# A change to a kernel

A Trainium2 kernel in raw Bass. Each change is traced through the code before it is run; then its result is given, and at the end why.

## The inputs

From the reference program:

~~~python
kernel_name = 'mk_seq_postln_d1_jaxref_r4_dfec09'
_drawn_inputs = setup_inputs
def setup_inputs(seed: int=0):
    np.random.seed(seed)
    _w = jnp.asarray
    def _L0_attn_setup():
        import jax, jax.numpy as jnp
        import numpy as np
        B, T, C = (4, 512, 256)
        NUM_HEADS = 16
        OUT_DIM = 256
        HEAD_DIM = OUT_DIM // NUM_HEADS
        key = jax.random.key(seed)
        kx, kk, kq, kv, kp = jax.random.split(key, 5)
        return {'x': jax.random.normal(kx, (B, T, C), dtype=jnp.float32), 'W_key': jax.random.normal(kk, (OUT_DIM, C), dtype=jnp.float32), 'W_query': jax.random.normal(kq, (OUT_DIM, C), dtype=jnp.float32), 'W_value': jax.random.normal(kv, (OUT_DIM, C), dtype=jnp.float32), 'W_proj': jax.random.normal(kp, (OUT_DIM, OUT_DIM), dtype=jnp.float32)}
    _L0_attn_in = _L0_attn_setup()
    def _L0_ffn_setup():
        import jax, jax.numpy as jnp
        import numpy as np
        DIM = 256
        NUM_EXPERTS = 8
        HIDDEN = 1024
        CAP_FACTOR = 2.0
        B, S = (4, 512)
        key = jax.random.key(seed)
        ks = jax.random.split(key, 6)
        scale_r = 1.0 / np.sqrt(DIM)
        scale_1 = 1.0 / np.sqrt(DIM)
        scale_2 = 1.0 / np.sqrt(HIDDEN)
        return {'x': jax.random.normal(ks[0], (B, S, DIM), dtype=jnp.float32), 'router_w': jax.random.uniform(ks[1], (NUM_EXPERTS, DIM), jnp.float32, -scale_r, scale_r), 'w1': jax.random.uniform(ks[2], (NUM_EXPERTS, DIM, HIDDEN), jnp.float32, -scale_1, scale_1), 'b1': jax.random.uniform(ks[3], (NUM_EXPERTS, HIDDEN), jnp.float32, -scale_1, scale_1), 'w2': jax.random.uniform(ks[4], (NUM_EXPERTS, HIDDEN, DIM), jnp.float32, -scale_2, scale_2), 'b2': jax.random.uniform(ks[5], (NUM_EXPERTS, DIM), jnp.float32, -scale_2, scale_2)}
    _L0_ffn_in = _L0_ffn_setup()
    _d = {'L0_attn_x': _L0_attn_in['x'], 'L0_attn_W_key': _L0_attn_in['W_key'], 'L0_attn_W_query': _L0_attn_in['W_query'], 'L0_attn_W_value': _L0_attn_in['W_value'], 'L0_attn_W_proj': _L0_attn_in['W_proj'], 'L0_ffn_router_w': _L0_ffn_in['router_w'], 'L0_ffn_w1': _L0_ffn_in['w1'], 'L0_ffn_b1': _L0_ffn_in['b1'], 'L0_ffn_w2': _L0_ffn_in['w2'], 'L0_ffn_b2': _L0_ffn_in['b2']}
    _x0 = _d['L0_attn_x']
    _d['L0_attn_x'] = jax.random.normal(jax.random.fold_in(jax.random.key(seed), 1), (8, 512, 256), dtype=_x0.dtype)
    del _x0
    return _d
def setup_inputs(seed=0):
    import zlib
    import numpy as np
    out = dict(_drawn_inputs(seed))
    spreads = {}
    factors = {'L0_ffn_b1': 8.0, 'L0_ffn_b2': 8.0}
    for name, (base, spread) in spreads.items():
        noise = np.random.default_rng([zlib.crc32(name.encode()), seed]).standard_normal(out[name].shape)
        drawn = base * np.exp(spread * noise) if base else spread * noise
        out[name] = jnp.asarray(drawn.astype(out[name].dtype))
    for name, factor in factors.items():
        out[name] = (out[name] * factor).astype(out[name].dtype)
    return out
~~~

## The kernel

This version passes the check below. Parts that the changes do not touch are left out, as marked.

~~~python
import numpy as np
import concourse.bass as bass
from concourse import mybir
from contextlib import ExitStack
F32 = mybir.dt.float32
F32R = mybir.dt.float32r
BF16 = mybir.dt.bfloat16
I32 = mybir.dt.int32
U32 = mybir.dt.uint32
ALU = mybir.AluOpType
ACT = mybir.ActivationFunctionType
AX = mybir.AxisListType
P = 128
B, T, C = 8, 512, 256
H, D = 16, 16
E, HID = 8, 1024
CAP = int(T * 2.0 / E) + 1
KC = C // P
TT = T // P
KH = HID // P
PAIRS = H // 2
GROUPS = H // 4
# ... lines 23 to 33 left out
ST_UNITS = (((0, 0, 0),), ((0, 1, 0), (0, 3, 384)), ((0, 2, 0), (1, 2, 256)), ((1, 0, 0),), ((1, 1, 0), (1, 3, 384)))
UP = len(ST_UNITS)
ST_AT = {(h, kb): (u, c) for u, unit in enumerate(ST_UNITS) for h, kb, c in unit}
# ... lines 37 to 41 left out
ST_RING, N_RING, PT_RING = 3, 2, 4
STAGES = (
    (0, 0, "res", 0, 0), (0, 0, "stack", 1, 1), (0, 2, "qk", 2, 0), (0, 6, "qk", 2, 1), (0, 8, "onorm", -1, 2),
    (1, 1, "onorm", -1, 3), (1, 3, "ot", -1, 0), (1, 4, "ot", -1, 1), (1, 6, "qk", 2, 2), (1, 8, "proj", -1, 0),
    (1, 9, "proj", -1, 1),
    (2, 0, "stack", 2, 0), (2, 1, "onorm", 0, 0), (2, 2, "qk", 2, 3), (2, 4, "v", 2, 0), (2, 6, "x1", -1, 0),
    (2, 7, "v", 2, 1), (2, 9, "x1t", -1, 0),
# ... lines 49 to 57 stand in the diff
            nat_b, nat_0 = (i + 2, 0) if g == 3 else (i + 1, (g + 1) * N_QUARTER)
            for k in range(10):
                if 0 <= i < B:
                    yield "st", i, (2 * g) * UP + k
                if 0 <= nat_b < B:
                    for n in range(N_QUARTER * k // 10, N_QUARTER * (k + 1) // 10):
                        yield "nat", nat_b, nat_0 + n
                group = i * GROUPS + g - 1
                if k in AV_PLACES and 0 <= group < B * GROUPS:
                    yield "av", group, AV_PLACES.index(k)
# ... lines 68 to 76 stand in the diff
        return ctx.enter_context(nc.psum_tensor(name, shape, dt))
    def sem(name):
        return ctx.enter_context(nc.semaphore(name))
# ... lines 80 to 82 left out
    rw = sb("rw", [P, KC, E], F32)
# ... lines 84 to 110 left out
    lg = sb("lg", [P, TT, E], F32)
    lge = sb("lge", [P, TT, E], F32)
# ... lines 113 to 115 left out
    st_ps = [pb(f"st_ps{n}", [P, T]) for n in range(ST_RING)]
    n_ps = [pb(f"n_ps{n}", [P, T]) for n in range(N_RING)]
    av_ps = pb("av_ps", [P, T])
# ... lines 119 to 124 stand in the diff
    consts = sem("consts")
    dve_step = sem("dve_step")
    xt_in = sem("xt_in")
# ... lines 128 to 145 left out
    dve_ready = sem("dve_ready")
    dve_free = sem("dve_free")
    var_ready = sem("var_ready")
    rstd_ready = sem("rstd_ready")
    x1_ready = sem("x1_ready")
# ... lines 151 to 156 stand in the diff
    @block.sync
    def _(sp):
        def load_xt(b):
            sp.dma_start(xt[:, :, :], xt_d[:, b * T:(b + 1) * T].rearrange("(k p) n -> p k n", p=P)).then_inc(xt_in, 16)
        load_xt(0)
        sp.dma_start(pt[:, 0, 0:3, :], wqkv_d.rearrange("(k p) n -> p k n", p=P)).then_inc(w_in, 16)
        sp.dma_start(wp[:, :, :], wp_d.rearrange("(k p) n -> p k n", p=P)).then_inc(w_in, 16)
        sp.dma_start(rw[:, :, :], rw_d.rearrange("(k p) n -> p k n", p=P)).then_inc(w_in, 16)
        for stage, b, n in steps():
            if stage == "split" and b + 1 < B:
                sp.wait_ge(x_split, b + 1)
                load_xt(b + 1)
            elif stage == "res":
                if b >= 2:
                    sp.wait_ge(x1_out, 32 * (b - 1))
                    sp.wait_ge(act_ready, act_no[("x1t", b - 2, 1)] + 1)
                sp.dma_start(res[:, b % 2, :, :], x_d[b * T:(b + 1) * T, :].rearrange("(t p) n -> p t n", p=P)).then_inc(res_in[b % 2], 16)
            elif stage == "qk":
                tile, which, half_ = 4 * b + n, n % 2, n // 2
                sp.wait_ge(qk_first, tile + 1)
                sp.wait_ge(qk_rest, tile + 1)
                if b >= 2:
                    sp.wait_ge(stack_in[half_][b % 2], 16 * (len(K_RUNS) + len(Q_RUNS)) * (b // 2))
                for part in range(3):
                    dst = part_d[which, b % 2, part, :, 8 * half_:8 * half_ + 8, :]
                    sp.dma_start(dst.rearrange("d h n -> h d n"), parts[:, tile % 2, part, :]).then_inc(parts_out[tile % 2], 16)
            elif stage == "stack":
                for parity in range(2):
                    sp.wait_ge(parts_out[parity], 48 * (2 * b + n + 1))
                if b >= 2:
                    sp.wait_ge(st_done, ((b - 2) * PAIRS + 4 * (n + 1)) * UP)
                for which, stack, runs in ((0, qst, Q_RUNS), (1, kst, K_RUNS)):
                    for at, count, first, step in runs:
                        src = part_d[which, b % 2, first:first + 1 + step * (count - 1):max(step, 1), :, 8 * n:8 * n + 8, :]
                        if step == 0:
                            src = src.to_broadcast([count, D, 8, T])
                        sp.dma_start(stack[at * D:(at + count) * D, b % 2, 8 * n:8 * n + 8, :],
                                     src.rearrange("i d h n -> i d (h n)")).then_inc(stack_in[n][b % 2], 16)
            elif stage == "nm":
# ... lines 196 to 206 stand in the diff
        def link(ins):
            made[0] += 1
            ins.then_inc(pool_step, 1)
            pool.wait_ge(pool_step, made[0])
        link(nc.gpsimd.memset(ident[:, :], 0.0))
        link(nc.gpsimd.affine_select(out=ident[:, :], in_=ident[:, :], compare_op=ALU.not_equal, fill=1.0, base=0,
                                     pattern=[[-1, P]], channel_multiplier=1))
        nc.gpsimd.tensor_copy(ident_b[:, :], ident[:, :]).then_inc(consts, 1)
        link(nc.gpsimd.memset(tri[:, :, :], 0.0))
        nc.gpsimd.affine_select(out=tri[:, :, :], in_=tri[:, :, :], compare_op=ALU.is_ge, fill=BIG_NEG, base=0,
                                pattern=[[0, 4], [-1, P]], channel_multiplier=1).then_inc(consts, 1)
        link(nc.gpsimd.memset(half[:, :], -0.5))
        two_ones = float(np.array([0x3F803F80], np.uint32).view(np.float32)[0])
        nc.gpsimd.memset(kst[KQ:KM, :, :, :].rearrange("p a h n -> p (a h n)").bitcast(F32), two_ones).then_inc(consts, 1)
# ... lines 221 to 226 stand in the diff
                pair, u = n // UP, n % UP
                tiles = [c // P for _, _, c in ST_UNITS[u]]
                x = pt[:, (b * PAIRS + pair) % PT_RING, u, :].rearrange("p (j q) -> p j q", q=P)
                x = x[:, tiles[0]:tiles[-1] + 1:max(1, tiles[-1] - tiles[0]), :]
                nc.gpsimd.affine_select(out=x, in_=x, compare_op=ALU.is_ge, fill=0.0, base=0,
                                        pattern=[[0, len(tiles)], [1, P]], channel_multiplier=-1).then_inc(masked, 1)
            elif stage == "qk":
# ... lines 234 to 240 left out
                link(nc.gpsimd.tensor_tensor(qk_r[:, :], qk_f[:, tile % 2, :], parts[:, tile % 2, 0, :], ALU.subtract))
                link(nc.gpsimd.tensor_tensor(parts[:, tile % 2, 1, :], qk_f[:, tile % 2, :], parts[:, tile % 2, 0, :], ALU.subtract))
                nc.gpsimd.tensor_tensor(parts[:, tile % 2, 2, :], qk_r[:, :], parts[:, tile % 2, 1, :], ALU.subtract).then_inc(qk_rest, 1)
            elif stage == "split":
                pool.wait_ge(x_hi, b + 1)
                nc.gpsimd.tensor_tensor(xt_lo[:, :, :], xt[:, :, :], xt_hi[:, :, :].bitcast(F32), ALU.subtract).then_inc(x_split, 1)
            elif stage == "x1":
# ... lines 248 to 250 left out
    def _(act):
        for stage, b, n in steps():
# ... lines 253 to 261 left out
            elif stage == "split":
# ... lines 263 to 266 left out
                nc.scalar.activation(xt_hi[:, :, :], xt[:, :, :], ACT.Copy).then_inc(x_hi, 1)
            elif stage == "av" and n == 3:
                act.wait_ge(av_done, b + 1)
                if b >= 2:
                    last = ("onorm", (b - 2) // GROUPS, (b - 2) % GROUPS)
                    act.wait_ge(dve_ready, dve_no[last] + 1)
                nc.scalar.activation(av_sb[:, b % 2, :], av_ps[:, :], ACT.Copy).then_inc(av_out, 1)
            elif stage == "qk":
# ... lines 275 to 278 left out
                nc.scalar.activation(parts[:, tile % 2, 0, :], act_ps[:, :], ACT.Copy).then_inc(qk_first, 1)
                nc.scalar.activation(qk_f[:, tile % 2, :], act_ps[:, :], ACT.Copy).then_inc(act_free, 1)
            elif stage == "v":
# ... lines 282 to 285 left out
                src = act_ps[:, :].rearrange("p (t h d) -> p t h d", t=2, h=H)
# ... lines 287 to 289 left out
            elif stage == "nm":
                if b >= 1:
                    act.wait_ge(rows_in, 48 * b)
                nc.scalar.activation(nmt[:, :], nm_ps[0:3 * H, 0:T], ACT.Copy).then_inc(act_free, 1)
            elif stage == "ot":
                if b >= 1:
                    act.wait_ge(dve_ready, dve_no[("proj", b - 1, 1)] + 1)
                nc.scalar.activation(o_t[:, n, :], act_ps[:, :], ACT.Copy).then_inc(act_free, 1)
            elif stage == "x1t":
                if b >= 1:
                    act.wait_ge(dve_ready, dve_no[("logit", b - 1, 0)] + 1)
                nc.scalar.activation(x1t[:, n, :], act_ps[:, :], ACT.Copy).then_inc(act_free, 1)
            elif stage == "logit":
                act.wait_ge(dve_free, dve_no[(stage, b, n)] + 1)
                if b >= 1:
                    act.wait_ge(scored, b)
                nc.scalar.activation(lge[:, :, :], lg[:, :, :], ACT.Exp).then_inc(lexp, 1)
    @block.vector
    def _(dve):
        made = [0]
        def link(ins):
            made[0] += 1
            ins.then_inc(dve_step, 1)
            dve.wait_ge(dve_step, made[0])
        dve.wait_ge(w_in, 48)
        raw = pt[:, 0, 0:3, :].rearrange("p a n -> p (a n)").rearrange("p (k n) -> p k n", k=KC)
        link(nc.vector.tensor_copy(w_hi[:, :, :], raw))
        nc.vector.tensor_tensor(w_lo[:, :, :], raw, w_hi[:, :, :].bitcast(F32), ALU.subtract).then_inc(w_split, 1)
        for stage, b, n in steps():
            if stage in BY_DVE:
                dve.wait_ge(dve_ready, dve_no[(stage, b, n)] + 1)
            if stage == "nat":
# ... lines 322 to 324 left out
                src = n_ps[at % N_RING][:, 0:heads * (qb + 1) * P].rearrange("p (h k) -> p h k", h=heads)
                nc.vector.tensor_reduce(out=nmax[:, b % 2, qb, h0:h0 + heads], in_=src, axis=AX.X, op=ALU.max, negate=True).then_inc(max_done, 1)
            elif stage == "nmcut":
# ... lines 328 to 333 left out
                nc.vector.tensor_tensor(nm3[:, :, 2, :], nmax_r[:, :, :], nm3[:, :, 1, :], ALU.subtract).then_inc(nm_parts, 1)
            elif stage == "onorm":
                src = dve_ps[:, :].rearrange("p (t j v) -> p t j v", t=TT, j=4)
# ... lines 337 to 340 left out
                nc.vector.tensor_tensor(dst, src[:, :, :, 0:D], rden[:, :, :].unsqueeze(3).to_broadcast([P, TT, 4, D]), ALU.mult).then_inc(dve_free, 1)
            elif stage == "proj":
                if n == 0:
                    dve.wait_ge(res_in[b % 2], 16 * (b // 2 + 1))
                rows = res[:, b % 2, 2 * n:2 * n + 2, :].rearrange("p t c -> p (t c)")
                nc.vector.scalar_tensor_tensor(out=rows, in0=dve_ps[:, :], scalar=O_SCALE, in1=rows,
                                               op0=ALU.mult, op1=ALU.add).then_inc(dve_free, 1)
                dve.wait_ge(dve_free, dve_no[(stage, b, n)] + 1)
                for t in (2 * n, 2 * n + 1):
                    ins = nc.vector.bn_stats(stats[:, t, :], res[:, b % 2, t, :])
                    if t % 2 == 0:
                        ins.then_inc(dve_step, 1)
                        made[0] += 1
                link(ins)
                for t in (2 * n, 2 * n + 1):
                    ins = nc.vector.bn_aggr(mv[:, t, :], stats[:, t, :])
                    if t % 2 == 0:
                        ins.then_inc(dve_step, 1)
                        made[0] += 1
                link(ins)
                if n == 1:
                    nc.vector.tensor_scalar_add(ve[:, :], mv[:, :, 1], EPS).then_inc(var_ready, 1)
            elif stage == "x1":
                dve.wait_ge(rstd_ready, b + 1)
                for t in range(TT):
                    row = res[:, b % 2, t, :]
                    nc.vector.tensor_scalar(row, row, mv[:, t, 0:1], rstd[:, t:t + 1], ALU.subtract, ALU.mult).then_inc(x1_ready, 1)
            elif stage == "logit":
                src = dve_ps[:, 0:TT * E].rearrange("p (t e) -> p t e", t=TT)
                link(nc.vector.tensor_reduce(out=lmax[:, :], in_=src, axis=AX.X, op=ALU.max))
# ... lines 371 to 376 stand in the diff
                link(nc.vector.reciprocal(linv[:, :], lsum[:, :]))
                nc.vector.tensor_tensor(scores[:, :, b, :], lge[:, :, :], linv[:, :].unsqueeze(2).to_broadcast([P, TT, E]), ALU.mult).then_inc(scored, 1)
    @block.tensor
    def _(pe):
# ... lines 381 to 383 left out
        for stage, b, n in steps():
            if stage in BY_ACT and act_no[(stage, b, n)]:
                pe.wait_ge(act_free, act_no[(stage, b, n)])
            if stage in BY_DVE and dve_no[(stage, b, n)]:
                pe.wait_ge(dve_free, dve_no[(stage, b, n)])
# ... lines 389 to 400 left out
            elif stage == "nat":
# ... lines 402 to 434 left out
            elif stage == "onorm":
# ... lines 436 to 439 left out
                ins.then_inc(dve_ready, 1)
            elif stage == "qk":
                which, half_ = n % 2, n // 2
                pe.wait_ge(x_split, b + 1)
                cols = slice(which * C + half_ * P, which * C + half_ * P + P)
# ... lines 445 to 448 left out
            elif stage == "v":
                for t in range(2):
                    toks = slice((2 * n + t) * P, (2 * n + t + 1) * P)
                    for at, (w, x) in enumerate(((w_hi, xt_hi), (w_hi, xt_lo), (w_lo, xt_hi))):
# ... lines 453 to 456 left out
            elif stage == "nm":
# ... lines 458 to 461 left out
            elif stage == "ot":
                pe.wait_ge(dve_free, dve_no[("onorm", b, 3)] + 1)
                for t in range(TT):
                    ins = nc.tensor.transpose(act_ps[:, t * P:(t + 1) * P], o_nat[:, t, n * P:(n + 1) * P], ident[:, :])
                ins.then_inc(act_ready, 1)
            elif stage == "proj":
                pe.wait_ge(act_free, act_no[("ot", b, 1)] + 1)
                for t in range(2):
                    toks = slice((2 * n + t) * P, (2 * n + t + 1) * P)
                    for k in range(KC):
                        ins = nc.tensor.matmul(dve_ps[:, t * C:(t + 1) * C], o_t[:, k, toks], wp[:, k, :], start=k == 0, stop=k == KC - 1)
                ins.then_inc(dve_ready, 1)
            elif stage == "x1t":
                pe.wait_ge(x1_ready, TT * (b + 1))
# ... lines 476 to 481 stand in the diff
                    for k in range(KC):
                        ins = nc.tensor.matmul(dve_ps[:, t * E:(t + 1) * E], x1t[:, k, t * P:(t + 1) * P], rw[:, k, :],
# ... lines 484 to 532 stand in the diff
    w2_raw = sb("w2_raw", [P, KH, C], F32)
    w1_hi = sb("w1_hi", [P, 2, KC, HID], F32R)
    w1_lo = sb("w1_lo", [P, 2, KC, HID], F32R)
    w2_hi = sb("w2_hi", [P, 2, KH, C], F32R)
    w2_lo = sb("w2_lo", [P, 2, KH, C], F32R)
    tok = sb("tok", [P, TOK_RING, 3, C], F32)
    tt_hi = sb("tt_hi", [P, TOK_RING, KC, 3 * P], F32R)
    tt_lo = sb("tt_lo", [P, TOK_RING, KC, 3 * P], F32R)
    g = sb("g", [P, G_RING, 3 * P], F32)
    h_hi = sb("h_hi", [P, 2, KH, 3 * P], F32R)
    h_lo = sb("h_lo", [P, 2, KH, 3 * P], F32R)
    y = sb("y", [P, B + 1, C], F32)
# ... lines 545 to 547 left out
    ve2 = sb("ve2", [P, 2, TT], F32)
    half2 = sb("half2", [P, TT], F32)
    rstd2 = sb("rstd2", [P, 2, TT], F32)
# ... lines 551 to 564 stand in the diff
    tp_hi = sem("tp_hi")
    tp_lo = sem("tp_lo")
    h_done = sem("h_done")
    g_done = sem("g_done")
    g_hi, g_lo = sem("g_hi"), sem("g_lo")
    y_done = sem("y_done")
    y_out = sem("y_out")
    y_ready = sem("y_ready")
    added = [sem(f"added{n}") for n in range(B + 1)]
    fin_in = [sem(f"fin_in{n}") for n in range(2)]
    fin_step = sem("fin_step")
    fin_var, fin_rstd, fin_done = sem("fin_var"), sem("fin_rstd"), sem("fin_done")
    fin_out = [sem(f"fin_out{n}") for n in range(2)]
    block = ctx.enter_context(nc.Block())
# ... lines 579 to 605 stand in the diff
        for b in range(B):
            sp.wait_ge(added[b], 16 * E)
            sp.wait_ge(added[LEFT], 16 * E)
            if b >= 2:
                sp.wait_ge(fin_out[b % 2], 16 * (b // 2))
            sp.dma_start(fin[:, b % 2, :, :], acc_d[b * T:(b + 1) * T, :].rearrange("(t p) n -> p t n", p=P)).then_inc(fin_in[b % 2], 16)
            if b:
                store(b - 1)
        store(B - 1)
        for n in range(2):
# ... lines 616 to 646 stand in the diff
        for b in range(B):
            pool.wait_ge(fin_var, b + 1)
# ... lines 649 to 715 stand in the diff
                    dve.wait_ge(y_done, 3 * (q - 1))
                hi = h_hi[:, q % 2, n, 0:cols]
                nc.vector.tensor_copy(hi, g[:, at % G_RING, 0:cols]).then_inc(g_hi, 1)
# ... lines 719 to 742 stand in the diff
            for t in range(TT):
                nc.vector.bn_stats(stats2[:, t, :], fin[:, b % 2, t, :]).then_inc(fin_step, 1)
            dve.wait_ge(fin_step, 2 * TT * b + TT)
# ... lines 746 to 750 left out
            for t in range(TT):
                row = fin[:, b % 2, t, :]
                nc.vector.tensor_scalar(row, row, mv2[:, b % 2, t, 0:1], rstd2[:, b % 2, t:t + 1], ALU.subtract, ALU.mult).then_inc(fin_done, 1)
# ... lines 754 to 767 stand in the diff
                    if q:
                        pe.wait_ge(tp_lo, KC * (q - 1) + k + 1)
                    for at, j in enumerate(tiles):
                        rows = rows_of(j)
# ... lines 772 to 783 stand in the diff
                terms = [(w, x, k) for w, x in ((w1_hi, tt_hi), (w1_hi, tt_lo), (w1_lo, tt_hi)) for k in range(KC)]
                for i, (w, x, k) in enumerate(terms):
                    ins = nc.tensor.matmul(h_ps[at % H_RING][:, 0:cols], w[:, e % 2, k, units], x[:, q % TOK_RING, k, 0:cols],
                                           start=i == 0, stop=i == len(terms) - 1)
                ins.then_inc(h_done, 1)
            elif stage == "down":
                at, rows = 3 * q + n, rows_of(tiles[n])
# ... lines 791 to 797 stand in the diff
                terms = [(x, w, m) for m in range(KH) for x, w in ((h_hi, w2_hi), (h_lo, w2_hi), (h_hi, w2_lo))]
                for i, (x, w, m) in enumerate(terms):
                    ins = nc.tensor.matmul(y_ps[at % Y_RING][0:rows, 0:C], x[:, q % 2, m, toks], w[:, e % 2, m, :],
                                           start=i == 0, stop=i == len(terms) - 1)
                ins.then_inc(y_done, 1)
def build(nc, xt_d, x_d, wqkv_d, wp_d, rw_d, w1_d, b1_d, w2_d, b2_d, out_d):
# ... lines 804 to 815 stand in the diff
    from concourse.bass_utils import run_bass_kernel_spmd
    x = np.asarray(L0_attn_x).reshape(B * T, C)
    wqkv = np.concatenate([np.asarray(L0_attn_W_query).T, np.asarray(L0_attn_W_key).T, np.asarray(L0_attn_W_value).T], axis=1)
    arrays = {
# ... lines 820 to 825 left out
        "in_b1": np.asarray(L0_ffn_b1).reshape(E, KH, P).transpose(2, 0, 1).reshape(P, E * KH),
# ... lines 827 to 829 left out
    arrays = {n: np.ascontiguousarray(a) for n, a in arrays.items()}
    nc = bacc.Bacc("TRN2", target_bir_lowering=False, num_devices=1)
    args = [nc.dram_tensor(n, a.shape, mybir.dt.from_np(a.dtype), kind="ExternalInput").ap() for n, a in arrays.items()]
    out = nc.dram_tensor("out_0", (B * T, C), F32, kind="ExternalOutput").ap()
    build(nc, *args, out)
    r = run_bass_kernel_spmd(nc, [arrays], core_ids=[0])
    return r.results[0]["out_0"].reshape(B, T, C)
~~~

## The check

Each version is built for the chip and then run in the instruction-level simulator with its race detector on. The run must end, and the outputs must be finite and agree with the reference within bounds. A version can fail by a data race, a semaphore race, a deadlock, NaN or inf, wrong values, a read of memory that it has not written, or a refusal by the build. The simulator fills memory that was never written with NaN and refuses most reads of bytes that still belong to an earlier tile.

## Change 1, to the kernel above

~~~diff
--- before.py
+++ after.py
@@ -49,9 +49,11 @@
     (3, 0, "nmcut", 1, 0), (3, 1, "onorm", 0, 1), (3, 2, "nm", 1, 0), (3, 3, "x1t", -1, 1), (3, 5, "logit", -1, 0), (3, 7, "split", 3, 0),
     (3, 9, "score", -1, 0),
 )
+EARLY = 6
+ROUNDS = -(-CAP // 8)
 AV_PLACES = (4, 5, 6, 7)
 BY_ACT = ("qk", "v", "nm", "ot", "x1t")
-BY_DVE = ("onorm", "proj", "logit")
+BY_DVE = ("onorm", "proj", "logit", "pick", "picked")
 def steps():
     for i in range(-3, B + 1):
         for g in range(4):
@@ -68,9 +70,22 @@
                 for gg, kk, stage, ahead, n in STAGES:
                     if (gg, kk) == (g, k) and 0 <= i + ahead < B:
                         yield stage, i + ahead, n
+                place = 10 * g + k
+                if i == B - 1 and place == 1:
+                    yield "pick", 0, 0
+                if i == B - 1 and place >= 3 and place % 2 and (place - 3) // 2 < ROUNDS:
+                    yield "round", 0, (place - 3) // 2
+                if i == B - 1 and place == 2 * ROUNDS + 3:
+                    yield "picked", 0, 0
 def numbers(stages):
     return {x: n for n, x in enumerate(x for x in steps() if x[0] in stages)}
-def attention(nc, ctx, xt_d, x_d, wqkv_d, wp_d, rw_d, x1_d, acc_d, ident, scores):
+def pick_round(nc, link, pool, best, at, r):
+    src, eight = pool[r % 2], slice(8 * r, 8 * r + 8)
+    link(nc.vector.max(best[:, eight], src[:, :]))
+    link(nc.vector.max_index(at[:, eight], best[:, eight], src[:, :]))
+    if r + 1 < ROUNDS:
+        link(nc.vector.match_replace(pool[(r + 1) % 2][:, :], best[:, eight], src[:, :], -1.0))
+def attention(nc, ctx, xt_d, x_d, wqkv_d, wp_d, rw_d, x1_d, acc_d, ident, scores, chosen):
     def sb(name, shape, dt):
         return ctx.enter_context(nc.sbuf_tensor(name, shape, dt))
     def pb(name, shape, dt=F32):
@@ -119,6 +134,12 @@
     act_ps = pb("act_ps", [P, T])
     dve_ps = pb("dve_ps", [P, T])
     nm_ps = act_ps[:, :].bitcast(BF16)
+    early = EARLY * E
+    row_pool = [sb(f"row_pool{n}", [early, T], F32) for n in range(2)]
+    best = sb("best", [early, 8 * ROUNDS], F32)
+    best_at = sb("best_at", [early, 8 * ROUNDS], U32)
+    best_f = sb("best_f", [early, 8 * ROUNDS], F32)
+    base_i = sb("base_i", [P, EARLY, E], I32)
     w_in = sem("w_in")
     w_split = sem("w_split")
     pool_step = sem("pool_step")
@@ -151,6 +172,9 @@
     x1_out = sem("x1_out")
     lexp = sem("lexp")
     scored = sem("scored")
+    best_ready = sem("best_ready")
+    left_in = sem("left_in")
+    bases = sem("bases")
     part_d = nc.dram_tensor("part_d", [2, 2, 3, D, H, T], BF16).ap()
     act_no, dve_no = numbers(BY_ACT), numbers(BY_DVE)
     block = ctx.enter_context(nc.Block())
@@ -196,11 +220,16 @@
                 sp.wait_ge(act_free, act_no[(stage, b, n)] + 1)
                 for at in range(3):
                     sp.dma_start(qst[KQ + at:KQ + at + 1, b % 2, :, :], nmt[at * H:(at + 1) * H, :]).then_inc(rows_in, 16)
+            elif stage == "picked":
+                sp.wait_ge(best_ready, 1)
+                sp.dma_start(chosen["left_f"][0:EARLY, :], best_f[:, P:P + 1]).then_inc(left_in, 16)
+                sp.dma_start(chosen["left_gate"][0:EARLY, :], best[:, P:P + 1]).then_inc(left_in, 16)
             elif stage == "x1":
                 sp.wait_ge(x1_ready, TT * (b + 1))
                 for dst in (x1_d, acc_d):
                     sp.dma_start(dst[b * T:(b + 1) * T, :].rearrange("(t p) n -> p t n", p=P), res[:, b % 2, :, :]).then_inc(x1_out, 16)
         sp.wait_ge(x1_out, 32 * B)
+        sp.wait_ge(left_in, 32)
     @block.gpsimd
     def _(pool):
         made = [0]
@@ -221,6 +250,7 @@
         pool.wait_ge(consts, 3)
         link(nc.gpsimd.memset(vaug[:, :, :, :, D:VW], 0.0))
         nc.gpsimd.memset(vaug[:, :, :, :, D:D + 1], 1.0).then_inc(consts, 1)
+        nc.gpsimd.iota(base_i[:, :, :], pattern=[[T, EARLY], [0, E]], base=0, channel_multiplier=0).then_inc(bases, 1)
         for stage, b, n in steps():
             if stage == "st":
                 pool.wait_ge(exp_done, (b * PAIRS * UP) + n + 1)
@@ -371,6 +401,18 @@
                 if b >= 1:
                     dve.wait_ge(lexp, b)
                 nc.vector.tensor_tensor(lg[:, :, :], src, lmax[:, :].unsqueeze(2).to_broadcast([P, TT, E]), ALU.subtract).then_inc(dve_free, 1)
+            elif stage == "pick":
+                nc.vector.tensor_copy(row_pool[0][:, :], dve_ps[0:early, :]).then_inc(dve_free, 1)
+                dve.wait_ge(dve_free, dve_no[(stage, b, n)] + 1)
+            elif stage == "round":
+                pick_round(nc, link, row_pool, best, best_at, n)
+                if n == ROUNDS - 1:
+                    nc.vector.tensor_copy(best_f[:, :], best_at[:, :]).then_inc(best_ready, 1)
+            elif stage == "picked":
+                dve.wait_ge(bases, 1)
+                src = dve_ps[:, 0:2 * early].rearrange("p (a b e) -> p a b e", a=2, b=EARLY)
+                link(nc.vector.tensor_tensor(chosen["tok_no"][:, 0:EARLY, :], src[:, 0, :, :], base_i[:, :, :], ALU.add))
+                nc.vector.tensor_copy(chosen["gate"][:, 0:EARLY, :], src[:, 1, :, :]).then_inc(dve_free, 1)
             elif stage == "score":
                 dve.wait_ge(lexp, b + 1)
                 link(nc.vector.tensor_reduce(out=lsum[:, :], in_=lge[:, :, :], axis=AX.X, op=ALU.add))
@@ -476,6 +518,16 @@
                 for t in range(TT):
                     ins = nc.tensor.transpose(act_ps[:, t * P:(t + 1) * P], res[:, b % 2, t, n * P:(n + 1) * P], ident[:, :])
                 ins.then_inc(act_ready, 1)
+            elif stage == "pick":
+                pe.wait_ge(scored, EARLY)
+                for t in range(TT):
+                    ins = nc.tensor.transpose(dve_ps[0:early, t * P:(t + 1) * P],
+                                              scores[:, t, 0:EARLY, :].rearrange("p b e -> p (b e)"), ident[:, :])
+                ins.then_inc(dve_ready, 1)
+            elif stage == "picked":
+                pe.wait_ge(best_ready, 1)
+                nc.tensor.transpose(dve_ps[:, 0:early], best_f[:, 0:P], ident[0:early, 0:early])
+                nc.tensor.transpose(dve_ps[:, early:2 * early], best[:, 0:P], ident[0:early, 0:early]).then_inc(dve_ready, 1)
             elif stage == "logit":
                 pe.wait_ge(act_free, act_no[("x1t", b, 1)] + 1)
                 for t in range(TT):
@@ -484,49 +536,72 @@
                                                start=k == 0, stop=k == KC - 1)
                 ins.then_inc(dve_ready, 1)
 LEFT = B
-CHUNKS = ((0, 1, LEFT), (2, 3, 4), (5, 6, 7))
-NQ = E * len(CHUNKS)
-ROUNDS = -(-CAP // 8)
-H_RING, Y_RING, TOK_RING, G_RING = 3, 3, 3, 3
-def chunk(q):
-    tiles = CHUNKS[q % len(CHUNKS)]
-    return q // len(CHUNKS), tiles, sum(rows_of(j) for j in tiles)
+CHUNKS = ((0, 1, 2), (3, 4, 5), (6, 7, LEFT))
+NC = len(CHUNKS)
+LATE = B - EARLY
+JOBS = [(0, 0), (0, 1), (1, 0), (1, 1), (0, 2), (1, 2)] + [(e, c) for e in range(2, E) for c in range(NC)]
+NQ = len(JOBS)
+H_RING, Y_RING, TOK_RING, G_RING = 3, 2, 3, 3
+DOWN_AT = (2, 5, 8)
 def rows_of(tile):
     return B if tile == LEFT else P
+def job(q):
+    e, c = JOBS[q]
+    return e, CHUNKS[c], sum(rows_of(j) for j in CHUNKS[c])
+def cuts_at():
+    first = {e: JOBS.index((e, 0)) for e in range(E)}
+    last = {e: max(q for q, (ee, _) in enumerate(JOBS) if ee == e) for e in range(E)}
+    return {e: max(first[e] - 2, last[e - 2] + 1 if e >= 2 else 0) for e in range(1, E)}, last
+CUT_AT, LAST_JOB = cuts_at()
 def expert_steps():
+    rounds = 0
+    yield "cut1", 0, 0
     yield "turn", 0, 0
+    yield "cut2", 0, 0
     yield "turn", 1, 0
-    for m in range(KH):
-        yield "up", 0, m
-    for q in range(NQ):
+    for q in range(-1, NQ):
         for m in range(KH + 1):
             if q + 1 < NQ and m < KH:
                 yield "up", q + 1, m
-            if m == 1 and q % 3 == 0 and q // 3 + 1 < E:
-                yield "cut1", q // 3 + 1, 0
-            if m == 1 and q % 3 == 1 and q // 3 + 1 < E:
-                yield "cut2", q // 3 + 1, 0
-            if m == 4 and q + 2 < NQ:
+            for e, at in CUT_AT.items():
+                if at == q and m in (1, 4):
+                    yield "cut1" if m == 1 else "cut2", e, 0
+            if q < 3 and rounds < ROUNDS and (m % 3 != 2 or q == 2):
+                yield "round", 0, rounds
+                rounds += 1
+                if rounds == ROUNDS:
+                    yield "picked", 0, 0
+            if q >= 0 and m == 4 and q + 2 < NQ:
                 yield "turn", q + 2, 0
-            if m in (2, 5, 8):
+            if q >= 0 and m in DOWN_AT:
                 yield "down", q, m // 3
-def experts(nc, ctx, x1_d, acc_d, w1_d, b1_d, w2_d, b2_d, out_d, ident, scores):
+def adds_before():
+    count, out = [0] * (B + 1), {}
+    for q, (e, c) in enumerate(JOBS):
+        for j in CHUNKS[c]:
+            others = [x for x in (range(B + 1) if j == LEFT else (j, LEFT))]
+            out[q, j] = {x: sum(1 for qq in range(q) if x in CHUNKS[JOBS[qq][1]] and JOBS[qq][0] != e) for x in others}
+            for x in others:
+                if x != j:
+                    out[q, j][x] = max([n + 1 for n, qq in enumerate([qq for qq in range(q) if x in CHUNKS[JOBS[qq][1]]])
+                                        if JOBS[qq][0] != e], default=0)
+            count[j] += 1
+    return out
+ADDS = adds_before()
+def experts(nc, ctx, x1_d, acc_d, w1_d, b1_d, w2_d, b2_d, out_d, ident, scores, chosen):
     def sb(name, shape, dt):
         return ctx.enter_context(nc.sbuf_tensor(name, shape, dt))
     def sem(name):
         return ctx.enter_context(nc.semaphore(name))
-    R = B * E
-    pool_s = [sb(f"pool_s{n}", [R, T], F32) for n in range(2)]
-    vals = sb("vals", [R, 8 * ROUNDS], F32)
-    idx = sb("idx", [R, 8 * ROUNDS], U32)
-    idx_f = sb("idx_f", [R, 8 * ROUNDS], F32)
-    base_i = sb("base_i", [P, B, E], I32)
+    late = LATE * E
+    tok_no, gate, left_f, left_gate = (chosen[n] for n in ("tok_no", "gate", "left_f", "left_gate"))
+    row_pool = [sb(f"late_pool{n}", [late, T], F32) for n in range(2)]
+    best = sb("late_best", [late, 8 * ROUNDS], F32)
+    best_at = sb("late_best_at", [late, 8 * ROUNDS], U32)
+    best_f = sb("late_best_f", [late, 8 * ROUNDS], F32)
+    base_i = sb("late_base_i", [P, LATE, E], I32)
     lbase_i = sb("lbase_i", [B, E], I32)
-    tok_no = sb("tok_no", [P, B, E], U32)
-    gate = sb("gate", [P, B, E], F32)
-    left_f = sb("left_f", [B, E], F32)
     left_no = sb("left_no", [B, E], U32)
-    left_gate = sb("left_gate", [B, E], F32)
     b1 = sb("b1", [P, E, KH], F32)
     b2 = sb("b2", [P, E, C], F32)
     w1_raw = sb("w1_raw", [P, KC, HID], F32)
@@ -551,14 +626,18 @@
     h_ps = [ctx.enter_context(nc.psum_tensor(f"h_ps{n}", [P, T], F32)) for n in range(H_RING)]
     y_ps = [ctx.enter_context(nc.psum_tensor(f"y_ps{n}", [P, T], F32)) for n in range(Y_RING)]
     tp_ps = [ctx.enter_context(nc.psum_tensor(f"tp_ps{n}", [P, T], F32)) for n in range(KC)]
-    sel_t = sem("sel_t")
-    sel_step = sem("sel_step")
-    bases = sem("bases")
-    sel_f = sem("sel_f")
-    left_in = sem("left_in")
-    sel_done = sem("sel_done")
+    pick_ps = ctx.enter_context(nc.psum_tensor("pick_ps", [P, T], F32))
+    rows_ready = sem("rows_ready")
+    rows_taken = sem("rows_taken")
+    dve_step2 = sem("dve_step2")
+    bases = sem("bases2")
+    best_ready = sem("best_ready2")
+    best_t = sem("best_t")
+    left_in = sem("left_in2")
+    picked = sem("picked")
     bias_in = sem("bias_in")
     w1_in, w2_in = sem("w1_in"), sem("w2_in")
+    w1_top, w2_top = sem("w1_top"), sem("w2_top")
     w1_cut, w2_cut = sem("w1_cut"), sem("w2_cut")
     tok_in = [sem(f"tok_in{n}") for n in range(TOK_RING)]
     tp_done = sem("tp_done")
@@ -579,27 +658,26 @@
     @block.sync
     def _(sp):
         def load_w1(e):
+            if e:
+                sp.wait_ge(w1_cut, e)
             sp.dma_start(w1_raw[:, :, :], w1_d[e].rearrange("(k p) n -> p k n", p=P)).then_inc(w1_in, 16)
         def load_w2(e):
+            if e:
+                sp.wait_ge(w2_cut, e)
             sp.dma_start(w2_raw[:, :, :], w2_d[e].rearrange("(k p) n -> p k n", p=P)).then_inc(w2_in, 16)
         load_w1(0)
         load_w2(0)
         sp.dma_start(b1[:, :, :], b1_d.rearrange("p (e m) -> p e m", e=E)).then_inc(bias_in, 16)
         sp.dma_start(b2[:, :, :], b2_d.rearrange("e c -> (e c)").rearrange("(o n) -> o n", o=1).to_broadcast([P, E * C])).then_inc(bias_in, 16)
-        sp.wait_ge(w1_cut, 2)
-        load_w1(1)
-        sp.wait_ge(w2_cut, 2)
-        load_w2(1)
-        sp.wait_ge(sel_f, 1)
-        sp.dma_start(left_f[:, :], idx_f[:, P:P + 1]).then_inc(left_in, 16)
-        sp.dma_start(left_gate[:, :], vals[:, P:P + 1]).then_inc(left_in, 16)
         for stage, q, n in expert_steps():
             if stage == "cut1" and q + 1 < E:
-                sp.wait_ge(w1_cut, 2 * (q + 1))
                 load_w1(q + 1)
             elif stage == "cut2" and q + 1 < E:
-                sp.wait_ge(w2_cut, 2 * (q + 1))
                 load_w2(q + 1)
+            elif stage == "picked":
+                sp.wait_ge(best_ready, 1)
+                sp.dma_start(left_f[EARLY:B, :], best_f[:, P:P + 1]).then_inc(left_in, 16)
+                sp.dma_start(left_gate[EARLY:B, :], best[:, P:P + 1]).then_inc(left_in, 16)
         def store(b):
             sp.wait_ge(fin_done, TT * (b + 1))
             sp.dma_start(out_d[b * T:(b + 1) * T, :].rearrange("(t p) n -> p t n", p=P), fin[:, b % 2, :, :]).then_inc(fin_out[b % 2], 16)
@@ -616,31 +694,33 @@
             sp.wait_ge(fin_out[n], 16 * B // 2)
     @block.gpsimd
     def _(pool):
-        nc.gpsimd.iota(base_i[:, :, :], pattern=[[T, B], [0, E]], base=0, channel_multiplier=0).then_inc(bases, 1)
-        nc.gpsimd.iota(lbase_i[:, :], pattern=[[0, E]], base=0, channel_multiplier=T).then_inc(bases, 1)
-        nc.gpsimd.memset(half2[:, :], -0.5).then_inc(bases, 1)
-        pool.wait_ge(sel_done, 4)
         def choice(e, j):
             return left_no[:, e:e + 1] if j == LEFT else tok_no[:, j, e:e + 1]
         def gather(q):
-            e, tiles, _ = chunk(q)
+            e, tiles, _ = job(q)
             if q >= TOK_RING:
                 pool.wait_ge(tp_done, KC * (q - TOK_RING + 1))
+            if LEFT in tiles:
+                pool.wait_ge(picked, 2)
             for at, j in enumerate(tiles):
                 nc.gpsimd.indirect_dma_start(tok[0:rows_of(j), q % TOK_RING, at, :], None, x1_d[:, :],
                                              bass.IndirectOffsetOnAxis(ap=choice(e, j), axis=0)).then_inc(tok_in[q % TOK_RING], 16)
-        for q in range(TOK_RING):
-            gather(q)
+        gather(0)
+        gather(1)
+        nc.gpsimd.iota(base_i[:, :, :], pattern=[[T, LATE], [0, E]], base=EARLY * T, channel_multiplier=0).then_inc(bases, 1)
+        nc.gpsimd.iota(lbase_i[:, :], pattern=[[0, E]], base=0, channel_multiplier=T).then_inc(bases, 1)
+        nc.gpsimd.memset(half2[:, :], -0.5).then_inc(bases, 1)
+        gather(2)
         for stage, q, n in expert_steps():
             if stage == "turn" and TOK_RING <= q + 1 < NQ:
                 gather(q + 1)
             elif stage == "down":
-                e, tiles, _ = chunk(q)
+                e, tiles, _ = job(q)
                 j = tiles[n]
                 pool.wait_ge(y_ready, 3 * q + n + 1)
-                if e:
-                    for other in (range(B + 1) if j == LEFT else (j, LEFT)):
-                        pool.wait_ge(added[other], 16 * e)
+                for other, count in ADDS[q, j].items():
+                    if count:
+                        pool.wait_ge(added[other], 16 * count)
                 nc.gpsimd.indirect_dma_start(acc_d[:, :], bass.IndirectOffsetOnAxis(ap=choice(e, j), axis=0),
                                              y[0:rows_of(j), j, :], None, compute_op=ALU.add).then_inc(added[j], 16)
         pool.wait_ge(bases, 3)
@@ -649,67 +729,62 @@
             nc.gpsimd.tensor_tensor(rstd2[:, b % 2, :], ve2[:, b % 2, :], half2[:, :], ALU.pow).then_inc(fin_rstd, 1)
     @block.scalar
     def _(act):
-        act.wait_ge(bias_in, 32)
         for stage, q, n in expert_steps():
             if stage == "turn":
-                _, _, cols = chunk(q)
+                _, _, cols = job(q)
                 for k in range(KC):
                     act.wait_ge(tp_done, KC * q + k + 1)
                     if q >= TOK_RING:
                         act.wait_ge(h_done, KH * (q - TOK_RING + 1))
                     nc.scalar.activation(tt_hi[:, q % TOK_RING, k, 0:cols], tp_ps[k][:, 0:cols], ACT.Copy).then_inc(tp_hi, 1)
             elif stage == "up":
-                e, _, cols = chunk(q)
+                e, _, cols = job(q)
                 at = KH * q + n
+                if at == 0:
+                    act.wait_ge(bias_in, 32)
                 act.wait_ge(h_done, at + 1)
                 if at >= G_RING:
                     act.wait_ge(g_lo, at - G_RING + 1)
                 nc.scalar.activation(g[:, at % G_RING, 0:cols], h_ps[at % H_RING][:, 0:cols], ACT.Gelu,
                                      bias=b1[:, e, n:n + 1]).then_inc(g_done, 1)
+            elif stage in ("cut1", "cut2"):
+                raw, hi, came, done = (w1_raw, w1_hi, w1_in, w1_top) if stage == "cut1" else (w2_raw, w2_hi, w2_in, w2_top)
+                if q >= 2:
+                    act.wait_ge(y_done, 3 * (LAST_JOB[q - 2] + 1))
+                act.wait_ge(came, 16 * (q + 1))
+                nc.scalar.activation(hi[:, q % 2, :, :], raw[:, :, :], ACT.Copy).then_inc(done, 1)
     @block.vector
     def _(dve):
         made = [0]
         def link(ins):
             made[0] += 1
-            ins.then_inc(sel_step, 1)
-            dve.wait_ge(sel_step, made[0])
-        def cut(raw, hi, lo, ready):
-            nc.vector.tensor_copy(hi, raw).then_inc(ready, 1)
-        dve.wait_ge(sel_t, 1)
-        link(nc.vector.tensor_copy(pool_s[0][:, :], y_ps[0][0:R, :]))
-        for r in range(ROUNDS):
-            src, best = pool_s[r % 2], slice(8 * r, 8 * r + 8)
-            link(nc.vector.max(vals[:, best], src[:, :]))
-            nc.vector.max_index(idx[:, best], vals[:, best], src[:, :]).then_inc(sel_step, 1)
-            made[0] += 1
-            if r + 1 < ROUNDS:
-                link(nc.vector.match_replace(pool_s[(r + 1) % 2][:, :], vals[:, best], src[:, :], -1.0))
-        dve.wait_ge(sel_step, made[0])
-        nc.vector.tensor_copy(idx_f[:, :], idx[:, :]).then_inc(sel_f, 1)
-        dve.wait_ge(w1_in, 16)
-        nc.vector.tensor_copy(w1_hi[:, 0, :, :], w1_raw[:, :, :]).then_inc(w1_cut, 1)
-        dve.wait_ge(w1_cut, 1)
-        nc.vector.tensor_tensor(w1_lo[:, 0, :, :], w1_raw[:, :, :], w1_hi[:, 0, :, :].bitcast(F32), ALU.subtract).then_inc(w1_cut, 1)
-        dve.wait_ge(w2_in, 16)
-        nc.vector.tensor_copy(w2_hi[:, 0, :, :], w2_raw[:, :, :]).then_inc(w2_cut, 1)
-        dve.wait_ge(w2_cut, 1)
-        nc.vector.tensor_tensor(w2_lo[:, 0, :, :], w2_raw[:, :, :], w2_hi[:, 0, :, :].bitcast(F32), ALU.subtract).then_inc(w2_cut, 1)
-        dve.wait_ge(sel_t, 3)
-        dve.wait_ge(bases, 3)
-        nc.vector.tensor_tensor(tok_no[:, :, :], y_ps[1][:, 0:R].rearrange("p (b e) -> p b e", b=B), base_i[:, :, :], ALU.add).then_inc(sel_done, 1)
-        nc.vector.tensor_copy(gate[:, :, :], y_ps[2][:, 0:R].rearrange("p (b e) -> p b e", b=B)).then_inc(sel_done, 1)
-        dve.wait_ge(left_in, 32)
-        nc.vector.tensor_tensor(left_no[:, :], left_f[:, :], lbase_i[:, :], ALU.add).then_inc(sel_done, 2)
-        dve.wait_ge(bias_in, 32)
+            ins.then_inc(dve_step2, 1)
+            dve.wait_ge(dve_step2, made[0])
         for stage, q, n in expert_steps():
             if stage == "turn":
-                _, _, cols = chunk(q)
+                _, _, cols = job(q)
                 for k in range(KC):
                     dve.wait_ge(tp_hi, KC * q + k + 1)
                     nc.vector.tensor_tensor(tt_lo[:, q % TOK_RING, k, 0:cols], tp_ps[k][:, 0:cols],
                                             tt_hi[:, q % TOK_RING, k, 0:cols].bitcast(F32), ALU.subtract).then_inc(tp_lo, 1)
+            elif stage == "round":
+                if n == 0:
+                    dve.wait_ge(rows_ready, 1)
+                    nc.vector.tensor_copy(row_pool[0][:, :], pick_ps[0:late, :]).then_inc(rows_taken, 1)
+                    dve.wait_ge(rows_taken, 1)
+                pick_round(nc, link, row_pool, best, best_at, n)
+                if n == ROUNDS - 1:
+                    nc.vector.tensor_copy(best_f[:, :], best_at[:, :]).then_inc(best_ready, 1)
+            elif stage == "picked":
+                dve.wait_ge(best_t, 1)
+                dve.wait_ge(bases, 3)
+                src = pick_ps[:, 0:2 * late].rearrange("p (a b e) -> p a b e", a=2, b=LATE)
+                link(nc.vector.tensor_copy(gate[:, EARLY:B, :], src[:, 1, :, :]))
+                nc.vector.tensor_tensor(tok_no[:, EARLY:B, :], src[:, 0, :, :], base_i[:, :, :], ALU.add).then_inc(picked, 1)
+                dve.wait_ge(left_in, 32)
+                nc.vector.tensor_tensor(left_no[:, :], left_f[:, :], lbase_i[:, :], ALU.add).then_inc(picked, 1)
             elif stage == "up":
-                _, _, cols = chunk(q)
+                _, _, cols = job(q)
                 at = KH * q + n
                 dve.wait_ge(g_done, at + 1)
                 if q >= 2 and n == 0:
@@ -719,24 +794,22 @@
                 dve.wait_ge(g_hi, at + 1)
                 nc.vector.tensor_tensor(h_lo[:, q % 2, n, 0:cols], g[:, at % G_RING, 0:cols], hi.bitcast(F32), ALU.subtract).then_inc(g_lo, 1)
             elif stage == "down":
-                e, tiles, _ = chunk(q)
+                e, tiles, _ = job(q)
                 j, at = tiles[n], 3 * q + n
-                rows = rows_of(j)
+                rows, before = rows_of(j), sum(j in CHUNKS[c] for _, c in JOBS[:q])
                 dve.wait_ge(y_done, at + 1)
-                if e:
-                    dve.wait_ge(added[j], 16 * e)
+                if at == 0:
+                    dve.wait_ge(bias_in, 32)
+                if before:
+                    dve.wait_ge(added[j], 16 * before)
                 nc.vector.tensor_tensor(y[0:rows, j, :], y_ps[at % Y_RING][0:rows, 0:C], b2[0:rows, e, :], ALU.add).then_inc(y_out, 1)
                 dve.wait_ge(y_out, at + 1)
                 by = left_gate[:, e:e + 1] if j == LEFT else gate[:, j, e:e + 1]
                 nc.vector.tensor_scalar(y[0:rows, j, :], y[0:rows, j, :], by, None, ALU.mult).then_inc(y_ready, 1)
             elif stage in ("cut1", "cut2"):
-                raw, hi, lo, came, done = ((w1_raw, w1_hi, w1_lo, w1_in, w1_cut) if stage == "cut1" else
-                                           (w2_raw, w2_hi, w2_lo, w2_in, w2_cut))
-                if q >= 2:
-                    dve.wait_ge(y_done, 3 * 3 * (q - 1))
-                dve.wait_ge(came, 16 * (q + 1))
-                nc.vector.tensor_copy(hi[:, q % 2, :, :], raw[:, :, :]).then_inc(done, 1)
-                dve.wait_ge(done, 2 * q + 1)
+                raw, hi, lo, top, done = ((w1_raw, w1_hi, w1_lo, w1_top, w1_cut) if stage == "cut1" else
+                                          (w2_raw, w2_hi, w2_lo, w2_top, w2_cut))
+                dve.wait_ge(top, q + 1)
                 nc.vector.tensor_tensor(lo[:, q % 2, :, :], raw[:, :, :], hi[:, q % 2, :, :].bitcast(F32), ALU.subtract).then_inc(done, 1)
         for b in range(B):
             dve.wait_ge(fin_in[b % 2], 16 * (b // 2 + 1))
@@ -754,14 +827,10 @@
     @block.tensor
     def _(pe):
         for t in range(TT):
-            ins = nc.tensor.transpose(y_ps[0][0:R, t * P:(t + 1) * P], scores[:, t, :, :].rearrange("p b e -> p (b e)"), ident[:, :])
-        ins.then_inc(sel_t, 1)
-        pe.wait_ge(sel_f, 1)
-        nc.tensor.transpose(y_ps[1][:, 0:R], idx_f[:, 0:P], ident[0:R, 0:R]).then_inc(sel_t, 1)
-        nc.tensor.transpose(y_ps[2][:, 0:R], vals[:, 0:P], ident[0:R, 0:R]).then_inc(sel_t, 1)
-        pe.wait_ge(sel_done, 4)
+            ins = nc.tensor.transpose(pick_ps[0:late, t * P:(t + 1) * P], scores[:, t, EARLY:B, :].rearrange("p b e -> p (b e)"), ident[:, :])
+        ins.then_inc(rows_ready, 1)
         for stage, q, n in expert_steps():
-            e, tiles, cols = chunk(q) if stage in ("turn", "up", "down") else (0, (), 0)
+            e, tiles, cols = job(q) if stage in ("turn", "up", "down") else (0, (), 0)
             if stage == "turn":
                 pe.wait_ge(tok_in[q % TOK_RING], 48 * (q // TOK_RING + 1))
                 for k in range(KC):
@@ -772,12 +841,16 @@
                         ins = nc.tensor.transpose(tp_ps[k][:, at * P:at * P + rows], tok[0:rows, q % TOK_RING, at, k * P:(k + 1) * P],
                                                   ident[0:rows, 0:rows])
                     ins.then_inc(tp_done, 1)
+            elif stage == "picked":
+                pe.wait_ge(best_ready, 1)
+                nc.tensor.transpose(pick_ps[:, 0:late], best_f[:, 0:P], ident[0:late, 0:late])
+                nc.tensor.transpose(pick_ps[:, late:2 * late], best[:, 0:P], ident[0:late, 0:late]).then_inc(best_t, 1)
             elif stage == "up":
                 at = KH * q + n
                 if n == 0:
                     pe.wait_ge(tp_hi, KC * (q + 1))
                     pe.wait_ge(tp_lo, KC * (q + 1))
-                    pe.wait_ge(w1_cut, 2 * (e + 1))
+                    pe.wait_ge(w1_cut, e + 1)
                 if at >= H_RING:
                     pe.wait_ge(g_done, at - H_RING + 1)
                 units = slice(n * P, (n + 1) * P)
@@ -791,7 +864,7 @@
                 if n == 0:
                     pe.wait_ge(g_hi, KH * (q + 1))
                     pe.wait_ge(g_lo, KH * (q + 1))
-                    pe.wait_ge(w2_cut, 2 * (e + 1))
+                    pe.wait_ge(w2_cut, e + 1)
                 if at >= Y_RING:
                     pe.wait_ge(y_out, at - Y_RING + 1)
                 toks = slice(n * P, n * P + rows)
@@ -804,12 +877,20 @@
     x1_d = nc.dram_tensor("x1", [B * T, C], F32).ap()
     acc_d = nc.dram_tensor("acc", [B * T, C], F32).ap()
     with ExitStack() as both:
-        ident = both.enter_context(nc.sbuf_tensor("ident", [P, P], F32))
-        scores = both.enter_context(nc.sbuf_tensor("scores", [P, TT, B, E], F32))
+        def sb(name, shape, dt):
+            return both.enter_context(nc.sbuf_tensor(name, shape, dt))
+        ident = sb("ident", [P, P], F32)
+        scores = sb("scores", [P, TT, B, E], F32)
+        chosen = {
+            "tok_no": sb("tok_no", [P, B, E], U32),
+            "gate": sb("gate", [P, B, E], F32),
+            "left_f": sb("left_f", [B, E], F32),
+            "left_gate": sb("left_gate", [B, E], F32),
+        }
         with ExitStack() as ctx:
-            attention(nc, ctx, xt_d, x_d, wqkv_d, wp_d, rw_d, x1_d, acc_d, ident, scores)
+            attention(nc, ctx, xt_d, x_d, wqkv_d, wp_d, rw_d, x1_d, acc_d, ident, scores, chosen)
         with ExitStack() as ctx:
-            experts(nc, ctx, x1_d, acc_d, w1_d, b1_d, w2_d, b2_d, out_d, ident, scores)
+            experts(nc, ctx, x1_d, acc_d, w1_d, b1_d, w2_d, b2_d, out_d, ident, scores, chosen)
 def kernel(L0_attn_x, L0_attn_W_key, L0_attn_W_query, L0_attn_W_value, L0_attn_W_proj,
            L0_ffn_router_w, L0_ffn_w1, L0_ffn_b1, L0_ffn_w2, L0_ffn_b2):
     import concourse.bacc as bacc
~~~

### Trace

1. Hunks in order.
 - `EARLY = 6`, `ROUNDS` moved, `BY_DVE` gains "pick" and "picked".
 - `steps()` yields "pick", "round" and "picked" while `i == B - 1`; `pick_round` is new.
 - Attention gains `row_pool`, `best`, `best_at`, `best_f`, `base_i` and semaphores `best_ready`, `left_in`, `bases`; SP, DVE and PE get branches, and Pool an `iota`, that use them and `dve_ps`.
 - Experts: `CHUNKS` regrouped, `JOBS` reorders (expert, chunk), `Y_RING` is 2, `CUT_AT`/`LAST_JOB` place the weight cuts, `expert_steps` starts at q = -1, `ADDS` replaces the scatter waits.
 - Buffers renamed; `pick_ps` added; semaphores `rows_ready`, `rows_taken`, `best_t`, `picked`, `w1_top`, `w2_top` added.
 - SP: loads wait `w1_cut`/`w2_cut` by e. Pool: gathers start at once. ACT takes the hi cut. DVE keeps the lo cut and runs the late rounds. PE waits `e + 1`.
 - `build` allocates `chosen` outside both stacks.

2. Attention schedule. CAP = 512*2/8 + 1 = 129, so ROUNDS = 17. At i = 7, "pick" is at place 1, rounds at places 3, 5, ..., 35, and "picked" at place 37, below 40. Are batches 0 to 5 scored by then? The "score" entry is (3, 9) with ahead -1, so batch 5 is scored at i = 6, and PE has `pe.wait_ge(scored, EARLY)`. Closed by that wait.

3. `dve_ps` sharing. The pick transposes write `dve_ps[0:48, :]` after the generic `pe.wait_ge(dve_free, ...)`, since "pick" is in `BY_DVE`. DVE copies to `row_pool[0]` with `then_inc(dve_free, 1)`, so a later PE writer cannot overwrite unread rows. "picked" writes 96 columns after `best_ready`, and DVE waits through `dve_ready`. Each group is single-shot transposes, so no accumulation is disturbed.

4. `pick_round` on DVE. Every instruction passes through `link`, so round r's reads of `pool[r % 2]` end before round r+1 rewrites it. The Trainium skill's VectorE page warns that a same-engine read after write is not safe without a semaphore; the links supply one. `best_f` is copied after the linked `max_index`. SP and PE both read after `best_ready`, and SP ends with `sp.wait_ge(left_in, 32)`. These bytes are ordered.

5. Space. PSUM in experts: h 3 + y 2 + tp 2 + pick 1 = 8 banks of 2 KiB, exactly full. SBUF in attention grows by two 2 KiB pools, three 544-byte arrays, 192 bytes, and 576 bytes of `chosen`. Many allocations there are left out, so no total can be formed.

6. Early gathers. `gather(0)` uses job (0, 0), tiles 0, 1, 2; `gather(1)` uses tiles 3, 4, 5; `gather(2)` is job (1, 0). All read `tok_no[:, 0:6, :]`, written by the attention "picked". The first job with tiles 6, 7, LEFT is q = 4, and `if LEFT in tiles: pool.wait_ge(picked, 2)` covers it.

7. Can that Pool wait block its own producers? Rounds: q = -1 gives m = 0, 1, 3, 4, 6, 7 (six), q = 0 six more, q = 1 gives m = 0, 1, 3, 4, 6, so the seventeenth round and "picked" fall at q = 1, m = 6. Pool reaches `gather(4)` at turn 3, q = 1, m = 4. Between these, DVE needs turn 3 (its gather was issued at turn 2), ups of job 2, and down (1, 1), whose `before` is 0. `bases` are incremented before any of this, and SP needs only w1_cut and w2_cut at 2, from the cuts at q = 0, and `best_ready`, from the seventeenth round. No cycle here.

8. Scatter order `ADDS`. For j itself the count is all earlier adds of j. For job 4, LEFT: x = 0 has adds by q = 0 (expert 0) and q = 2 (expert 1), so the count is 2. For job 5, LEFT: x = 0 gives 1, since q = 2 is the same expert; tile 0's second add already waited on the first, so 16 cannot be met by mixed increments. Job 6, tile 0: own 2, LEFT 2. Rows of one expert are distinct, so skipping same-expert pairs is sound.

9. Cut placement. `first` is {0: 0, 1: 2, 2: 6, 3: 9, ...}; `last` is {0: 4, 1: 5, 2: 8, ...}. Hence CUT_AT[1] = max(0, 0) = 0; CUT_AT[2] = max(6 - 2, 4 + 1) = 5; CUT_AT[3] = max(7, 6) = 7; CUT_AT[4] = max(10, 9) = 10. Does each cut come before the first "up" of its expert? The up of job q+1 is yielded during iteration q.
 - Expert 1: up (2, 0) at iteration 1, cuts at iteration 0. Good.
 - Expert 3: up (9, 0) at iteration 8, cuts at 7. Good.
 - Expert 2: up (6, 0) at iteration 5, m = 0; cut1 at iteration 5, m = 1. The up comes first.

10. Follow iteration 5 on each engine. JOBS[6] = (2, 0).
 - PE at ("up", 6, 0): n == 0, so `pe.wait_ge(w1_cut, e + 1)` needs 3. The cuts for experts 0 and 1 have brought `w1_cut` to 2. PE stops.
 - ACT at the same step: at = 48, `act.wait_ge(h_done, at + 1)` needs 49. Only the stopped PE group gives that increment. ACT's cut1 for expert 2, which increments `w1_top`, is its later step.
 - DVE at the same step: `dve.wait_ge(g_done, at + 1)` needs 49 from ACT. DVE's cut1, whose subtract does `then_inc(done, 1)` on `w1_cut`, lies behind it.
 
 Could another source lift `w1_cut` to 3? Its only increment is the DVE lo subtract, once per expert. Could the cut be met earlier in the generator? The test `if at == q and m in (1, 4)` stands after the `yield "up"` line and cannot fire at m = 0. Each engine's wait is in its own instruction stream, so a later instruction cannot pass it. PE waits on DVE, DVE on ACT, ACT on PE: a closed cycle on every schedule.

11. Remaining places, briefly. Raw weights: `load_w1(e)` waits `w1_cut` at e; the lo subtract follows `w1_top`, so both readers of `w1_raw` are done. The hi overwrite for expert 2 would wait `y_done` at 15, jobs 0 to 4 complete. `y` rows are reused after `added[j]` at 16*before. `pick_ps` is rewritten only after `best_ready`, which follows `rows_taken`. The late writes to `tok_no[:, 6:8, :]` do not touch the columns being gathered.

12. Weighing. No earlier race or illegal operand showed in the printed lines; the unformed SBUF total in attention is a small risk of a build refusal. The cycle at up (6, 0) is certain and is met first: the kernel is expected to hang after job 5's ups, with PE waiting for the third `w1_cut`. The forecast is a deadlock.

Verdict before the run: it deadlocks (chance of passing: 3 in 100).

### Result

The version deadlocked.

~~~text
DeadlockException: Deadlock detected!
simulate(): machine quiescent with 5 timeline(s) still parked — deadlock:
  Core 0: ACT waits for PE, PE waits for DVE, DVE waits for ACT.
  Core 0: ACT is stuck at I-8781 (EventSemaphore, just before kernel.py:748): h_done (Sem161) is 48 and must be >= 49. PE I-11687 (Matmult, kernel.py:859) would add 1, but comes 6 instructions after I-11681, where PE is stuck; 143 more instructions would add to it.
  Core 0: PE is stuck at I-11681 (EventSemaphore, just before kernel.py:859): w1_cut (Sem153) is 2 and must be >= 3. DVE I-9772 (TensorTensor, kernel.py:813) would add 1, but comes 5 instructions after I-9763, where DVE is stuck; 5 more instructions would add to it.
  Core 0: DVE is stuck at I-9763 (EventSemaphore, just before kernel.py:793): g_done (Sem162) is 48 and must be >= 49. ACT I-8782 (Activation, kernel.py:748) would add 1, but comes 1 instruction after I-8781, where ACT is stuck; 143 more instructions would add to it.
  Core 0: PL is stuck at I-8020 (EventSemaphore, just before kernel.py:724): y_ready (Sem167) is 15 and must be >= 16. DVE I-9781 (TensorScalarPtr, kernel.py:808) would add 1, but comes 10 instructions after I-9763, where DVE is stuck; 56 more instructions would add to it.
  Core 0: SP is stuck at I-7795 (DMACopy, kernel.py:663): w1_cut (Sem153) is 2 and must be >= 3. DVE I-9772 (TensorTensor, kernel.py:813) would add 1, but comes 5 instructions after I-9763, where DVE is stuck; 5 more instructions would add to it.
~~~

## Trying a fix

Steps 9 and 10 found it: CUT_AT[2] is 5, so PE's `w1_cut` 2 of 3, DVE's `g_done` and ACT's `h_done` 48 of 49 form the cycle. Expert 2's first cut must move to iteration 4, where only an `h_done` wait, not `y_done`, can already be met.

~~~diff
--- before.py
+++ after.py
@@ -552,5 +552,5 @@
     first = {e: JOBS.index((e, 0)) for e in range(E)}
     last = {e: max(q for q, (ee, _) in enumerate(JOBS) if ee == e) for e in range(E)}
-    return {e: max(first[e] - 2, last[e - 2] + 1 if e >= 2 else 0) for e in range(1, E)}, last
+    return {e: ((first[e] - 2, 1), (max(first[e] - 2, last[e - 2] + 1 if e >= 2 else 0), 4)) for e in range(1, E)}, last
 CUT_AT, LAST_JOB = cuts_at()
 def expert_steps():
@@ -564,6 +564,6 @@
             if q + 1 < NQ and m < KH:
                 yield "up", q + 1, m
-            for e, at in CUT_AT.items():
-                if at == q and m in (1, 4):
+            for e, places in CUT_AT.items():
+                if (q, m) in places:
                     yield "cut1" if m == 1 else "cut2", e, 0
             if q < 3 and rounds < ROUNDS and (m % 3 != 2 or q == 2):
@@ -751,5 +751,8 @@
                 raw, hi, came, done = (w1_raw, w1_hi, w1_in, w1_top) if stage == "cut1" else (w2_raw, w2_hi, w2_in, w2_top)
                 if q >= 2:
-                    act.wait_ge(y_done, 3 * (LAST_JOB[q - 2] + 1))
+                    if stage == "cut1":
+                        act.wait_ge(h_done, KH * (LAST_JOB[q - 2] + 1))
+                    else:
+                        act.wait_ge(y_done, 3 * (LAST_JOB[q - 2] + 1))
                 act.wait_ge(came, 16 * (q + 1))
                 nc.scalar.activation(hi[:, q % 2, :, :], raw[:, :, :], ACT.Copy).then_inc(done, 1)
~~~

At iteration 4 ACT needs `h_done` 40, supplied by job 4's ups in iteration 3, before expert 0's w1 buffers are overwritten. Expert 2's w2 cut stays at iteration 5, after `y_done` 15 and before down (6, 0). The other experts keep their places. No buffer is added. The main risk is a fault later than job 5 that the hang hid; the printed scatter counts and rings show none. Chance of passing: 88 in 100.

The patched version passed the check.

The run confirms that the patched version ends with right values in the simulator; it was not run on a chip. The patch cures the fault and gives up no part of the change. The cause's "must move to iteration 4, where only an `h_done` wait" is too strong: a cut after down (4, 2), still in iteration 4, would find `y_done` at 15. No run tested the new `h_done` wait apart from the move.

## Why change 1 failed

The deciding rule comes from the code and the message: each engine issues its own stream in order, so the instruction that a wait needs must not stand, in its own stream, behind a wait that depends, directly or through other engines, on a later instruction of the engine that is waiting.

Before the change each expert had three jobs in a row. cut1 of expert e stood in iteration 3e - 3, and its first up in iteration 3e - 1. A chip would hang too (not run), since the Trainium skill's debugging page names unsatisfiable semaphore waits as a cause of hangs.

The trace in hindsight. Steps 9 and 10 decided it.

Recounted and right: 17 rounds ending at q = 1, m = 6; "picked" in attention at place 37; `ADDS` counts 2 and 1 for tile 0 under jobs 4 and 5; the `y_done` wait of 15 in step 11, which the patched version keeps for the w2 cut only.

Step 5 left the SBUF total open because allocations are left out; a program that was built and simulated settles that doubt. The trace named no second fault, and the passing run showed none. The patched version keeps the gathers, rounds and `ADDS` waits that steps 6 to 8 cleared.

To carry over. When jobs are reordered or a producing step is moved, for buffer reuse or otherwise, compare its place in the shared step order with its first consumer, including the order of yields inside one iteration, on every engine whose stream holds both.
